# Gated recurrence, routed experts, expert mixture and quantised feed-forward layer

A Trainium2 kernel in raw Bass, and a series of changes to it. Each change is traced through the code, then its result is given.

The kernel first runs a 256-step gated recurrence over 16 sequences, in tiles of 128 rows, with PE, ACT and DVE handing each step on by counted semaphores while SP stores finished rows from the two halves of `hrow` to `rows_d`. DVE then routes every row, and 39 slot tiles of 256 rows go through the experts: Pool gathers rows, PE multiplies fp16 high and low parts, ACT and DVE form the hidden values, and Pool scatters results to `pairs_d`. SP brings these back through `o_in`, Pool adds them to `x1`, and a mixture stage and a quantised feed-forward stage follow in 8 groups of 512 rows. Meanwhile the later weights pass through the two slots of `stage`, counted by `mw_in` and `mw_used`. All ordering between engines is written by hand as increments and waits.

## The inputs

The reference program's inputs, by name, type and shape:

~~~text
x: float32 [16, 256, 256]
cond_1024: float32 [16, 256]
L0_cond_W: float32 [256, 512]
L0_cond_b: float32 [256]
L0_cond_alpha: float32 [256]
L0_ffn_gate_w: float32 [256, 8]
L0_ffn_gate_b: float32 [8]
L0_ffn_w1: float32 [8, 256, 1024]
L0_ffn_b1: float32 [8, 1024]
L0_ffn_w2: float32 [8, 1024, 256]
L0_ffn_b2: float32 [8, 256]
L1_cond_router_w: float32 [8, 256]
L1_cond_router_t_w: float32 [8, 256]
L1_cond_router_bias: float32 [8]
L1_cond_sw1: float32 [512, 256]
L1_cond_sw3: float32 [512, 256]
L1_cond_sw2: float32 [256, 512]
L1_cond_rw1: float32 [8, 128, 256]
L1_cond_rw2: float32 [8, 256, 128]
L1_ffn_w1: float32 [1024, 256]
L1_ffn_b1: float32 [1024]
L1_ffn_w2: float32 [256, 1024]
L1_ffn_b2: float32 [256]
~~~

## The kernel

This version passes the check below. Parts that the changes do not touch are left out, as marked.

~~~python
from contextlib import ExitStack
import concourse.bass as bass
from concourse import mybir
P = 128
BATCH, STEPS, D = 16, 256, 256
N = BATCH * STEPS
TILES = N // P
STEPS_PER_TILE = P // BATCH
DC = D // P
E = 8
F = 1024
FC = F // P
HS = 512
HSC = HS // P
GT = 4
GROUPS = TILES // GT
GN = GT * P
RING = 4
W_SCALE = 256.0
A_SCALE = 16.0
PRE_SCALE = W_SCALE
MAGIC = 12582912.0
ST = 256
SQ = ST // P
PAIRS = 2 * N
SLOT_TILES = (PAIRS + E * (ST - 1)) // ST
BLOCKS = SLOT_TILES * SQ
JOBS = 9
EPS_GATE = 1e-9
EPS_QUANT = 1e-8
FAR = 1e30
ALU = mybir.AluOpType
ACT = mybir.ActivationFunctionType
AX = mybir.AxisListType
# ... lines 35 to 39 left out
RMAX = bass.bass_isa.ReduceOp.max
HC = HSC + E
U_SHARED, U_ROUTED = 1, 1 + 2 * HSC
U_NEXT = U_ROUTED + E
U_OUT = U_NEXT + DC
U_PAIR = U_OUT + GT
UNITS = U_PAIR + GT * E // 2
PRE_UNITS = 1 + DC
YG = GT * (1 + E)
MIX_SCALE = W_SCALE * A_SCALE
LINKS = 24
V_SCALE = 4.0
OUT_SCALE = W_SCALE * V_SCALE
C_LANE, C_BLOCK = 0, P
C_TILE = C_BLOCK + BLOCKS
C_PAD = C_TILE + 2 * TILES
C_PART = C_PAD + BLOCKS
C_SLOT_TILE = C_PART + 1
C_TRI = C_SLOT_TILE + SLOT_TILES
CONSTS = C_TRI + P
def build_program(nc, zT, xn, h0T, WT, b_row, alphaT, gate_wT, gate_b, w1T, b1T, w2T, b2, rwT, rtwT, rbias,
                  sw1T, sw3T, sw2T, rw1T, rw2T, fw1n, fb1T, fw2n, fb2, const, rows_d, pairs_d, out):
    ctx = ExitStack()
    with ctx:
        def sb(name, shape, dt):
            return ctx.enter_context(nc.sbuf_tensor(name, shape, dt))
        def sem(name):
            return ctx.enter_context(nc.semaphore(name))
        ps = ctx.enter_context(nc.psum_tensor("ps", [P, 8, 512], F32))
        W = sb("W", [P, 2, E, 2, 2048], F16)
# ... lines 70 to 161 left out
        row_of = sb("row_of", [P, BLOCKS], U32)
        pair_of = sb("pair_of", [P, BLOCKS], U32)
        expert_of = sb("expert_of", [P, SLOT_TILES], I32)
        row_now = sb("row_now", [P, 2, SQ], U32)
        pair_now = sb("pair_now", [P, 2, SQ], U32)
        b1_now = sb("b1_now", [P, 2, FC], F32)
        w_scale = sb("w_scale", [P, 1], F32)
        inv = sb("inv", [P, 2], F32)
        neg_magic = sb("neg_magic", [P, 1], F32)
        sw = sb("sw", [P, FC + DC], F32)
        swr = sb("swr", [P, FC + DC], F32)
        fb1 = sb("fb1", [P, FC], F32)
        sc1 = sb("sc1", [P, FC], F32)
        imax = sb("imax", [P, FC, 4], F32)
        ymax = sb("ymax", [P, GROUPS], F32)
        pmax = sb("pmax", [P, 2], F32)
        gmax = sb("gmax", [P, 2], F32)
# ... lines 179 to 222 left out
        pair_idx = sem("pair_idx")
        b1_ready = sem("b1_ready")
        xg_in = [sem(f"xg_in{i}") for i in range(2)]
        xT_ps = sem("xT_ps")
        xT_ready = sem("xT_ready")
        out_ready = sem("out_ready")
        pairs_out = [sem(f"pairs_out{i}") for i in range(2)]
        mw_in = [sem(f"mw_in{i}") for i in range(2)]
        mw_used = sem("mw_used")
        x_in = [sem(f"x_in{i}") for i in range(2)]
        o_arrived = [sem(f"o_arrived{i}") for i in range(2)]
        x1_step = sem("x1_step")
        x1_ready = sem("x1_ready")
        mix_start = sem("mix_start")
        diag_ready = sem("diag_ready")
        bq2_in = sem("bq2_in")
# ... lines 239 to 291 left out
        def link(dve, ins):
            count["v"] += 1
            ins.then_inc(vchain, 1)
            dve.wait_ge(vchain, count["v"])
# ... lines 296 to 355 left out
            link(dve, dve.scalar_tensor_tensor(r, a, float(P), s1, ALU.mult, ALU.add))
            link(dve, dve.tensor_scalar(s1, a, TILES + 0.5, -float(N), ALU.is_gt, ALU.mult))
            link(dve, dve.tensor_tensor(row_of[:], r, s1, ALU.add))
            link(dve, dve.tensor_scalar(s2, a, 0.5, None, ALU.is_lt))
            link(dve, dve.tensor_tensor(s2, s2, cst[:, C_PAD:C_PAD + BLOCKS], ALU.mult))
            dve.scalar_tensor_tensor(pair_of[:], r, -float(P), s2, ALU.add, ALU.add).then_inc(route_done, 1)
        def psh(b):
            return ps[:, b].bitcast(F16)
        def bank_of(u):
            return u % 8
        def mix_groups(eng, mix):
            mix(0, 0)
            with eng.Fori(0, GROUPS // 2 - 1) as i:
                mix(2 * i + 1, 1)
                mix(2 * i + 2, 0)
            mix(GROUPS - 1, 1)
        def is_last(g):
            return isinstance(g, int) and g == GROUPS - 1
        def acc_index(p, q, j):
            return GT + 2 * GT * p + 4 * (q // 2) + 2 * j + q % 2
        def mixture_pe(pe):
# ... lines 377 to 405 left out
            def transposes(g, s):
                pe.wait_ge(xn_lo if s else xn_hi, g + 1)
                for k in range(DC):
                    for q in range(GT):
                        last = pe.transpose(psh(bank_of(U_NEXT + s))[:, k * GN + q * P:k * GN + (q + 1) * P],
                                            xsn[:, s, q * D + k * P:q * D + (k + 1) * P], identh[:])
                last.then_inc(unit, 1)
            pe.wait_ge(out_ready, SLOT_TILES)
            pe.wait_ge(mix_start, 1)
            for k in range(DC):
# ... lines 416 to 463 left out
        def mixture_act(act):
            def input_hi(g):
                act.wait_ge(x1_ready, g + 1)
                act.activation(xsn[:, 0], x1[:, bass.ds(GT * g, GT)].rearrange("p q d -> p (q d)"), ACT.Copy,
                               scale=A_SCALE).then_inc(xn_hi, 1)
# ... lines 469 to 475 left out
            def mix(g, buf):
# ... lines 477 to 489 left out
                for c in range(HC):
                    u = U_SHARED + 2 * c if c < HSC else U_ROUTED + c - HSC
                    act.wait_ge(unit, base + u + 1)
                    if c < HSC:
                        act.wait_ge(sa_used, HSC * g + max(c - 1, 0))
                        act.activation(v32[:, c % 2], ps[:, bank_of(u)], ACT.Tanh, scale=0.5 / MIX_SCALE)\
                           .then_inc(th_ready, 1)
# ... lines 497 to 508 left out
        def mixture_dve(dve):
            dve.wait_ge(l2_psum, SLOT_TILES)
            rep_b = [P, P // BATCH, BATCH]
            link(dve, dve.tensor_copy(h0rep[:, 0].rearrange("p (r b) -> p r b", b=BATCH), h0[:, 0:1].broadcast_to(rep_b)))
# ... lines 513 to 526 left out
            def mix(g, buf):
# ... lines 528 to 601 left out
                dve.tensor_reduce(ymax[:, bass.ds(g, 1)], y[:, bass.ds(GT * g, GT)].rearrange("p q d -> p (q d)"),
                                  AX.X, ALU.max).then_inc(ymax_in, 1)
            mix_groups(dve, mix)
        def psb(b, n=1):
            return ps[:, b:b + n].rearrange("p b n -> p (b n)").bitcast(BF16)
        def ffn_pe(pe):
            pe.wait_ge(y_acc, YG * GROUPS)
            pe.wait_ge(mw_used, 11)
            for k in range(DC):
                for c in range(FC):
# ... lines 612 to 635 left out
            pe.wait_ge(wt_cp, 5)
            pe.wait_ge(yq_T, GROUPS)
            def row_max(f):
                for n in range(4):
                    if not (isinstance(f, int) and f == 0):
                        pe.wait_ge(ia_mx, 4 * (f - 1) + n + 1)
                    for m in range(2):
                        for k in range(DC):
                            last = pe.matmul(ps[:, 2 * n + m], w1qT[:, k, bass.ds(f * P, P)],
                                             yqT[:, k, (2 * n + m) * GN:(2 * n + m + 1) * GN],
                                             start=(k == 0), stop=(k == DC - 1))
                    last.then_inc(ia_ps, 1)
            row_max(0)
            with pe.Fori(1, FC) as f:
                row_max(f)
            pe.wait_ge(ia_mx, 4 * FC)
            with pe.Fori(0, GROUPS) as g:
                for f in range(FC):
                    pe.wait_ge(hb_h, FC * g + max(f - 3, 0))
                    for k in range(DC):
                        last = pe.matmul(ps[:, f % 4], w1qT[:, k, f * P:(f + 1) * P], yqT[:, k, bass.ds(GN * g, GN)],
                                         start=(k == 0), stop=(k == DC - 1))
                    last.then_inc(hb_ps, 1)
                for q in range(GT):
                    if q == 0:
                        pe.wait_ge(ob_s, GT * g)
                    for f in range(FC):
                        if q == 0:
                            pe.wait_ge(hb_q, FC * g + f + 1)
                        last = pe.matmul(ps[:, 4 + q, 0:D], hq[:, f, q * P:(q + 1) * P], w2qT[:, f],
                                         start=(f == 0), stop=(f == FC - 1))
                    last.then_inc(ob_ps, 1)
        def ffn_act(act):
            for n in range(4):
                act.wait_ge(wt_ps, n + 1)
                dst = w1qT[:, n] if n < 2 else w2qT[:, FC // 2 * (n - 2):FC // 2 * (n - 1)].rearrange("p f d -> p (f d)")
                act.activation(dst, psb(n), ACT.Copy).then_inc(wt_cp, 1)
            act.wait_ge(wt_ps, 5)
            act.activation(rs2, ps[:, 4, 0:D], ACT.Copy).then_inc(wt_cp, 1)
            def transposed(g):
                act.wait_ge(yq_ps, g + 1)
                act.activation(yqT[:, :, g * GN:(g + 1) * GN], psb(5 + g % 2).rearrange("p (k n) -> p k n", k=DC),
                               ACT.Copy).then_inc(yq_T, 1)
            for g in range(GROUPS):
# ... lines 680 to 682 left out
                act.activation(yqn[:, (g % 2) * GT * D:(g % 2 + 1) * GT * D],
                               y[:, GT * g:GT * g + GT].rearrange("p q d -> p (q d)"), ACT.Relu,
                               bias=neg_magic[:]).then_inc(yq_n, 1)
                if g >= 1:
                    transposed(g - 1)
            transposed(GROUPS - 1)
            act.wait_ge(bq_ready, 1)
            with act.Fori(0, GROUPS) as g:
                for f in range(FC):
                    act.wait_ge(hb_ps, FC * g + f + 1)
                    act.wait_ge(hb_q, FC * g + max(f - 1, 0))
                    act.activation(v32[:, f % 2], ps[:, f % 4], ACT.Relu, scale=sc1[:, f:f + 1],
                                   bias=fb1[:, f:f + 1]).then_inc(hb_h, 1)
        pool_steps = [0]
        def then_pool(pool, ins):
            pool_steps[0] += 1
            ins.then_inc(pool_step, 1)
            pool.wait_ge(pool_step, pool_steps[0])
        def round_bias(dve, b, scale, r):
            link(dve, dve.reciprocal(r, scale))
            link(dve, dve.tensor_tensor(b, b, r, ALU.mult))
            link(dve, dve.tensor_scalar(b, b, MAGIC, MAGIC, ALU.add, ALU.subtract))
            return dve.tensor_tensor(b, b, scale, ALU.mult)
        def ffn_dve(dve):
            dve.wait_ge(ymax_in, GROUPS)
            link(dve, dve.memset(neg_magic[:], -MAGIC))
            dve.tensor_reduce(pmax[:, 0:1], ymax[:], AX.X, ALU.max).then_inc(mx_in, 1)
            dve.wait_ge(mx_out, 1)
            link(dve, dve.reciprocal(inv[:, 0:1], gmax[:, 0:1]))
# ... lines 712 to 719 left out
            def row_max(f):
                for n in range(4):
                    dve.wait_ge(ia_ps, 4 * f + n + 1)
                    dve.tensor_reduce(imax[:, f, n:n + 1], ps[:, 2 * n:2 * n + 2].rearrange("p b n -> p (b n)"),
                                      AX.X, ALU.max).then_inc(ia_mx, 1)
            with dve.Fori(0, FC) as f:
                row_max(f)
            dve.wait_ge(ia_mx, 4 * FC)
            dve.wait_ge(bq_ready, 1)
            link(dve, dve.tensor_reduce(hmax[:], imax[:], AX.X, ALU.max))
            link(dve, dve.tensor_tensor(hmax[:], hmax[:], sc1[:], ALU.mult))
            link(dve, dve.tensor_tensor(hmax[:], hmax[:], fb1[:], ALU.add))
            dve.tensor_reduce(pmax[:, 1:2], hmax[:], AX.X, ALU.max).then_inc(mx_in, 1)
            dve.wait_ge(mx_out, 2)
            link(dve, dve.reciprocal(inv[:, 1:2], gmax[:, 1:2]))
            dve.wait_ge(wt_cp, 5)
            link(dve, dve.tensor_scalar(rs2, rs2, gmax[:, 1:2], None, ALU.mult))
            dve.wait_ge(bq2_in, 16)
            round_bias(dve, bq2, rs2, vs[:, 0, 0:D]).then_inc(bq_ready, 1)
            with dve.Fori(0, GROUPS) as g:
                for f in range(FC):
                    dve.wait_ge(hb_h, FC * g + f + 1)
                    dve.tensor_scalar(v32[:, f % 2], v32[:, f % 2], inv[:, 1:2], 255.0, ALU.mult, ALU.min)\
                       .then_inc(hb_s, 1)
                    if f == 0:
                        dve.wait_ge(ob_ps, GT * g)
                    dve.wait_ge(hb_s, FC * g + f + 1)
                    dve.tensor_scalar(hq[:, f], v32[:, f % 2], MAGIC, MAGIC, ALU.add, ALU.subtract).then_inc(hb_q, 1)
                for q in range(GT):
                    dve.wait_ge(ob_ps, GT * g + q + 1)
                    dve.tensor_tensor(vs[:, q % 3, 0:D], ps[:, 4 + q, 0:D], rs2, ALU.mult).then_inc(ob_s, 1)
                    if q == 0:
                        dve.wait_ge(xb_ready, g + 1)
                    dve.wait_ge(ob_s, GT * g + q + 1)
                    dve.tensor_tensor(x1[:, GT * g + q], x1[:, GT * g + q], vs[:, q % 3, 0:D], ALU.add).then_inc(ob, 1)
        def ffn_pool(pool):
            def add_results(g, h, p):
                pool.wait_ge(x_in[p], 16 * h + 16)
                pool.wait_ge(o_arrived[p], 32 * h + 32)
                pool.tensor_tensor(o_in[:, p, 0], o_in[:, p, 0], o_in[:, p, 1], ALU.add).then_inc(x1_step, 1)
                pool.wait_ge(x1_step, g + 1)
                xg_ = x1[:, bass.ds(GT * g, GT)]
                pool.tensor_tensor(xg_, xg_, o_in[:, p, 0], ALU.add).then_inc(x1_ready, 1)
            for p in range(2):
                add_results(p, 0, p)
            for c in range(DC):
                pool.tensor_scalar(diag[:, c], ident[:], sw[:, FC + c:FC + c + 1], None, ALU.mult)\
                    .then_inc(diag_ready, 1)
            with pool.Fori(1, GROUPS // 2) as h:
                for p in range(2):
                    add_results(2 * h + p, h, p)
            pool.wait_ge(mx_in, 1)
            then_pool(pool, pool.partition_all_reduce(gmax[:, 0:1], pmax[:, 0:1], P, RMAX))
            then_pool(pool, pool.tensor_scalar(gmax[:, 0:1], gmax[:, 0:1], 1.0 / 3.0, EPS_QUANT, ALU.mult, ALU.max))
            pool.tensor_scalar(gmax[:, 0:1], gmax[:, 0:1], 1.0 / 255.0, None, ALU.mult).then_inc(mx_out, 1)
            pool.wait_ge(mx_in, 2)
            then_pool(pool, pool.partition_all_reduce(gmax[:, 1:2], pmax[:, 1:2], P, RMAX))
            pool.tensor_scalar(gmax[:, 1:2], gmax[:, 1:2], EPS_QUANT, 1.0 / 255.0, ALU.max, ALU.mult).then_inc(mx_out, 1)
            pool.wait_ge(bq_ready, 2)
            wide = bq2.rearrange("p (a d) -> p a d", a=1).broadcast_to([P, GT, D])
            with pool.Fori(0, GROUPS) as g:
                xg = x1[:, bass.ds(GT * g, GT)]
                pool.tensor_tensor(xg, xg, wide, ALU.add).then_inc(xb_ready, 1)
        def slot_tiles(eng, tile):
            for n in range(JOBS):
                tile(n, n // 2, n % 2)
            with eng.Fori(0, (SLOT_TILES - 2 - JOBS) // 2) as i:
                tile(2 * i + JOBS, i + JOBS // 2, 1)
                tile(2 * i + JOBS + 1, i + JOBS // 2 + 1, 0)
            for n in range(SLOT_TILES - 2, SLOT_TILES):
                tile(n, n // 2, n % 2)
        def is_tile(n, k):
            return isinstance(n, int) and n == k
        def experts_pe(pe):
            def transposes(n, m, p):
                pe.wait_ge(xg_in[p], 32 * m + 32)
                for s in range(2):
                    for k in range(DC):
                        for q in range(SQ):
                            c = (s * DC + k) * ST + q * P
                            last = pe.transpose(psh(6)[:, c:c + P], xg[:, p, q, (s * DC + k) * P:(s * DC + k + 1) * P],
                                                identh[:])
                last.then_inc(xT_ps, 1)
            pe.wait_ge(w_split, 96)
            pe.wait_ge(route_done, 1)
            transposes(0, 0, 0)
            def tile(n, m, p):
                e = pe.value_load(expert_of[0:1, bass.ds(n, 1)], min_val=0, max_val=E - 1)
                of_e = lambda a: a.rearrange("p a n -> p (a n)")
                pe.wait_ge(xT_ready, n + 1)
                for f in range(FC):
                    if not (is_tile(n, 0) and f < 4):
                        pe.wait_ge(l1_v, FC * n + f - 3)
                    for i, (a, b) in enumerate(((0, 0), (0, 1), (1, 0))):
                        for k in range(DC):
                            last = pe.matmul(ps[:, f % 4, 0:ST],
                                             of_e(W1[:, bass.ds(e, 1), a, k, f * P:(f + 1) * P]), xT[:, p, b, k],
                                             start=(i == 0 and k == 0), stop=(i == 2 and k == DC - 1))
                    last.then_inc(l1_psum, 1)
                if not is_tile(n, SLOT_TILES - 1):
                    transposes(n + 1, m + p, 1 - p)
                if not is_tile(n, 0):
                    pe.wait_ge(out_ready, n)
                for q in range(SQ):
                    pe.matmul(ps[:, 4 + q, 0:D], a_ones[:], of_e(b2s[:, bass.ds(e, 1)]), start=True, stop=False)
                for f in range(FC):
                    pe.wait_ge(l1_hid, FC * n + f + 1)
                    for i, (a, b) in enumerate(((0, 0), (1, 0), (0, 1))):
                        for q in range(SQ):
                            last = pe.matmul(ps[:, 4 + q, 0:D], hid[:, a, f, q * P:(q + 1) * P],
                                             of_e(W2[:, bass.ds(e, 1), b, f]), start=False,
                                             stop=(i == 2 and f == FC - 1))
                last.then_inc(l2_psum, 1)
            slot_tiles(pe, tile)
        def experts_act(act):
            def transposed(n, p):
                act.wait_ge(xT_ps, n + 1)
                act.activation(xT[:, p].rearrange("p s k n -> p (s k n)"), psh(6), ACT.Copy).then_inc(xT_ready, 1)
            def results(n, m, p):
                act.wait_ge(l2_psum, n + 1)
                if not is_tile(m, 0):
                    act.wait_ge(pairs_out[p], 32 * m)
                act.activation(obuf[:, p], ps[:, 4:4 + SQ, 0:D], ACT.Copy, scale=1.0 / (W_SCALE * A_SCALE))\
                   .then_inc(out_ready, 1)
            transposed(0, 0)
            def tile(n, m, p):
                if not is_tile(n, 0):
                    results(n - 1, m - 1 + p, 1 - p)
                for f in range(FC):
                    act.wait_ge(l1_psum, FC * n + f + 1)
                    if f == 0:
                        act.wait_ge(b1_ready, n + 1)
                    if not (is_tile(n, 0) and f < 4):
                        act.wait_ge(l1_hid, FC * n + f - 3)
                    act.activation(v4[:, f % 4], ps[:, f % 4, 0:ST], ACT.Relu, bias=b1_now[:, p, f:f + 1],
                                   scale=A_SCALE / W_SCALE).then_inc(l1_v, 1)
                if not is_tile(n, SLOT_TILES - 1):
                    transposed(n + 1, 1 - p)
            slot_tiles(act, tile)
            results(SLOT_TILES - 1, SLOT_TILES // 2, 0)
        def split_piece(dve, c):
            dve.wait_ge(mw_in[c % 2], 16 * (c // 2) + 16)
            hi, lo = l1w[:, 0, 1024 * c:1024 * (c + 1)], l1w[:, 1, 1024 * c:1024 * (c + 1)]
            link(dve, dve.tensor_scalar(hi, stage[:, c % 2], W_SCALE, None, ALU.mult))
            dve.scalar_tensor_tensor(lo, stage[:, c % 2], W_SCALE, hi, ALU.mult, ALU.subtract).then_inc(mw_used, 1)
        def ffn_rows(c):
            a, n = (4 * c, 4) if c < 2 else (FC + c - 2, 1)
# ... lines 867 to 875 left out
        def quantise_piece(pool, c):
            pool.wait_ge(wm_ready, c + 1)
            r, st = ffn_rows(c)
            for k in range(r.stop - r.start):
                then_pool(pool, pool.tensor_scalar(st[:, k], st[:, k], swr[:, r.start + k:r.start + k + 1], None, ALU.mult))
            st = stage[:, (7 + c) % 2]
            then_pool(pool, pool.tensor_scalar(st, st, -128.0, 127.0, ALU.max, ALU.min))
            then_pool(pool, pool.tensor_scalar(st, st, MAGIC, None, ALU.add))
            pool.tensor_scalar(wq_n[:, c // 2, 1024 * (c % 2):1024 * (c % 2) + 1024], st, MAGIC, None, ALU.subtract)\
                .then_inc(mw_used, 1)
            pool.wait_ge(mw_used, 7 + c + 1)
        def experts_dve(dve):
            def tile(n, m, p):
                for f in range(FC):
                    dve.wait_ge(l1_v, FC * n + f + 1)
                    if f == 0 and not is_tile(n, 0):
                        dve.wait_ge(l2_psum, n)
                    dve.tensor_copy(hid[:, 0, f], v4[:, f % 4]).then_inc(split0, 1)
                    dve.wait_ge(split0, FC * n + f + 1)
                    dve.tensor_tensor(hid[:, 1, f], v4[:, f % 4], hid[:, 0, f], ALU.subtract).then_inc(l1_hid, 1)
                if isinstance(n, int):
                    if n < 4:
                        for c in range(2 * n, min(2 * n + 2, 7)):
                            split_piece(dve, c)
                    elif n < 8:
                        scale_piece(dve, n - 4)
                    if n == 3:
                        link(dve, dve.tensor_scalar(rw_s[:, 0], rw[:], W_SCALE, None, ALU.mult))
                        link(dve, dve.scalar_tensor_tensor(rw_s[:, 1], rw[:], W_SCALE, rw_s[:, 0], ALU.mult,
                                                           ALU.subtract))
            slot_tiles(dve, tile)
        def experts_pool(pool):
            def row_indices(n, m, p):
                if not is_tile(m, 0):
                    pool.wait_ge(xg_in[p], 32 * m)
                    pool.wait_ge(xT_ps, n - 1)
                pool.tensor_copy(row_now[:, p], row_of[:, bass.ds(SQ * n, SQ)]).then_inc(row_idx, 1)
                pool.wait_ge(row_idx, n + 1)
            def gather(p):
                for q in range(SQ):
                    pool.indirect_dma_start(out=xg[:, p, q], out_offset=None, in_=rows_d,
                                            in_offset=bass.IndirectOffsetOnAxis(ap=row_now[:, p, q:q + 1], axis=0))\
                        .then_inc(xg_in[p], 16)
            def pair_indices(n, m, p):
                if not is_tile(m, 0):
                    pool.wait_ge(pairs_out[p], 32 * m)
                pool.tensor_copy(pair_now[:, p], pair_of[:, bass.ds(SQ * n, SQ)]).then_inc(pair_idx, 1)
                pool.wait_ge(pair_idx, n + 1)
                pool.wait_ge(out_ready, n + 1)
            def scatter(p):
                for q in range(SQ):
                    pool.indirect_dma_start(out=pairs_d, in_=obuf[:, p, q], in_offset=None,
                                            out_offset=bass.IndirectOffsetOnAxis(ap=pair_now[:, p, q:q + 1], axis=0))\
                        .then_inc(pairs_out[p], 16)
            def expert(n):
                return pool.value_load(expert_of[0:1, bass.ds(n, 1)], min_val=0, max_val=E - 1)
            def bias(n, p, e):
                if not is_tile(n, 0) and not is_tile(n, 1):
                    pool.wait_ge(l1_v, FC * n - FC)
                pool.tensor_copy(b1_now[:, p], b1s[:, bass.ds(e, 1)].rearrange("p a n -> p (a n)")).then_inc(b1_ready, 1)
                pool.wait_ge(b1_ready, n + 1)
            pool.wait_ge(route_done, 1)
            pool.wait_ge(row_out[0], 16 * (TILES // 2 + 1))
            pool.wait_ge(row_out[1], 16 * TILES // 2)
            for n in range(2):
                row_indices(n, 0, n)
                gather(n)
            bias(0, 0, expert(0))
            def tile(n, m, p):
                more = not (isinstance(n, int) and n >= SLOT_TILES - 2)
                if more:
                    row_indices(n + 2, m + 1, p)
                if not is_tile(n, 0):
                    pair_indices(n - 1, m - 1 + p, 1 - p)
                if not is_tile(n, SLOT_TILES - 1):
                    e = expert(n + 1)
                if more:
                    gather(p)
                if not is_tile(n, 0):
                    scatter(1 - p)
                if not is_tile(n, SLOT_TILES - 1):
                    bias(n + 1, 1 - p, e)
                if isinstance(n, int) and 5 <= n < JOBS:
                    quantise_piece(pool, n - 5)
            slot_tiles(pool, tile)
            pair_indices(SLOT_TILES - 1, SLOT_TILES // 2, 0)
            scatter(0)
        block = ctx.enter_context(nc.Block())
        @block.sync
        def _(sp):
            sp.dma_start(wst, WT).then_inc(w_in, 16)
            sp.dma_start(h0[:], h0T).then_inc(w_in, 16)
            sp.dma_start(alpha[:], alphaT).then_inc(w_in, 16)
# ... lines 969 to 974 left out
            sp.dma_start(b2st[32:33], b2).then_inc(small_in, 16)
            sp.dma_start(gb_row[:], gate_b.broadcast_to([P, E])).then_inc(small_in, 16)
            sp.dma_start(b1s[:], b1T).then_inc(small_in, 16)
            sp.dma_start(rw[:], rwT).then_inc(small_in, 16)
            sp.dma_start(rtw[:], rtwT).then_inc(small_in, 16)
            sp.dma_start(rb_row[:], rbias.broadcast_to([P, E])).then_inc(small_in, 16)
            sp.dma_start(fb1[:], fb1T).then_inc(small_in, 16)
            sp.dma_start(cst, const).then_inc(small_in, 16)
            def keep_rows(i, j):
                sp.wait_ge(row_cp, 2 * RING * i + 2 * j + 2)
                sp.dma_start(rows_d[bass.ds(P * RING * i + P * j, P)], hrow[:, j % 2]).then_inc(row_out[j % 2], 16)
            def next_z(i, j):
                sp.wait_ge(u_ready, 32 * i + 8 * j + 8)
                sp.dma_start(z[:, j], zT[:, RING * i + j + RING]).then_inc(z_in[j], 16)
            with sp.Fori(0, TILES // RING - 1) as i:
                for j in range(RING):
                    keep_rows(i, j)
                    next_z(i, j)
            for j in range(RING):
                keep_rows(TILES // RING - 1, j)
            keep_rows(TILES // RING, 0)
            pieces = [sw1T, sw3T, sw2T, rw1T[:, 0:1], rw1T[:, 1:2], rw2T[:, 0:E // 2], rw2T[:, E // 2:],
                      fw1n[:, 0:FC // 2], fw1n[:, FC // 2:], fw2n[:, 0:1], fw2n[:, 1:2]]
            sp.wait_ge(w_split, 96)
            for c, piece in enumerate(pieces):
                if c >= 2:
                    sp.wait_ge(mw_used, c - 1)
                sp.dma_start(stage[:, c % 2].rearrange("p (c n) -> p c n", c=piece.shape[1]), piece)\
                  .then_inc(mw_in[c % 2], 16)
            pairs_in = pairs_d[0:PAIRS].rearrange("(k j p) d -> p k j d", k=2, p=P)
            sp.wait_ge(l2_psum, SLOT_TILES)
            sp.dma_start(x1[:, 0:GT], xn[:, 0:GT]).then_inc(x_in[0], 16)
            sp.wait_ge(pairs_out[0], 16 * (SLOT_TILES + 1))
            sp.wait_ge(pairs_out[1], 16 * (SLOT_TILES - 1))
            def results(g, p):
                for k in range(2):
                    sp.dma_start(o_in[:, p, k], pairs_in[:, k, bass.ds(GT * g, GT)]).then_inc(o_arrived[p], 16)
            results(0, 0)
            sp.dma_start(x1[:, GT:2 * GT], xn[:, GT:2 * GT]).then_inc(x_in[1], 16)
            results(1, 1)
            sp.dma_start(bq2, fb2.broadcast_to([P, D])).then_inc(bq2_in, 16)
            with sp.Fori(1, GROUPS // 2) as h:
                for p in range(2):
                    sp.wait_ge(x1_ready, 2 * h + p - 1)
                    sp.dma_start(x1[:, bass.ds(2 * GT * h + GT * p, GT)], xn[:, bass.ds(2 * GT * h + GT * p, GT)])\
                      .then_inc(x_in[p], 16)
                    results(2 * h + p, p)
            with sp.Fori(0, GROUPS) as g:
                sp.wait_ge(ob, GT * g + GT)
                sp.dma_start(out[:, bass.ds(GT * g, GT)], x1[:, bass.ds(GT * g, GT)]).then_inc(out_done, 16)
            sp.wait_ge(out_done, 16 * GROUPS)
        @block.gpsimd
        def _(pool):
            pool.memset(b_mat, 0.0).then_inc(const0, 1)
            pool.memset(hring[:, 1], 0.0).then_inc(const0, 1)
            pool.memset(b2s[:], 0.0).then_inc(idents, 1)
            pool.memset(a_ones[:], A_SCALE).then_inc(idents, 1)
            for e in range(E):
                pool.memset(prio[:, e:e + 1], float(E - e)).then_inc(idents, 1)
            pool.memset(ident[:], 0.0).then_inc(idents, 1)
            pool.wait_ge(idents, 11)
            pool.affine_select(out=ident[:], in_=ident[:], compare_op=ALU.not_equal, fill=1.0, base=0,
                               pattern=[[-1, P]], channel_multiplier=1).then_inc(idents, 1)
            pool.wait_ge(idents, 12)
            pool.tensor_copy(identh[:], ident[:]).then_inc(idents, 1)
            pool.tensor_copy(identb[:], ident[:]).then_inc(idents, 1)
            pool.memset(sums[:], 0.0).then_inc(idents, 1)
            pool.memset(w_scale[:], W_SCALE).then_inc(idents, 1)
            pool.memset(ones16, 1.0).then_inc(idents, 1)
            def load(e, c):
                src = (w1T, w2T)[c // 2][bass.ds(e, 1)].rearrange("a p n -> p (a n)")
                pool.dma_start(stage[:, c % 2], src[:, 1024 * (c % 2):1024 * (c % 2) + 1024]).then_inc(piece_in[c % 2], 16)
            def split(e, c):
                st, n = stage[:, c % 2], slice(1024 * (c % 2), 1024 * (c % 2) + 1024)
                hi, lo = (W[:, c // 2, bass.ds(e, 1), s, n].rearrange("p a n -> p (a n)") for s in range(2))
                done = 12 * e + 3 * c
                pool.wait_ge(piece_in[c % 2], 32 * e + 16 * (c // 2) + 16)
                pool.tensor_tensor(st, st, w_scale[:].broadcast_to([P, 1024]), ALU.mult).then_inc(w_split, 1)
                pool.wait_ge(w_split, done + 1)
                pool.tensor_copy(hi, st).then_inc(w_split, 1)
                pool.wait_ge(w_split, done + 2)
                pool.tensor_tensor(lo, st, hi, ALU.subtract).then_inc(w_split, 1)
                pool.wait_ge(w_split, done + 3)
            pool.wait_ge(idents, 17)
            load(0, 0)
            load(0, 1)
            with pool.Fori(0, E - 1) as e:
                for c in range(4):
                    split(e, c)
                    load(e + c // 2, (c + 2) % 4)
            for c in range(4):
                split(E - 1, c)
                if c < 2:
                    load(E - 1, c + 2)
            pool.wait_ge(small_in, 144)
            for n, r in enumerate((0, 32)):
                pool.tensor_scalar(b2st[r:r + 1], b2st[r:r + 1], W_SCALE, None, ALU.mult).then_inc(b2_ready, 1)
                pool.wait_ge(b2_ready, 2 * n + 1)
                pool.tensor_copy(b2s[r:r + 1], b2st[r:r + 1]).then_inc(b2_ready, 1)
                pool.wait_ge(b2_ready, 2 * n + 2)
            pool.tensor_tensor(b2s[32:33], b2st[32:33], b2s[32:33], ALU.subtract).then_inc(b2_ready, 1)
            pool.wait_ge(b2_ready, 5)
            pool.tensor_copy(tri, cst[:, C_TRI:CONSTS]).then_inc(b2_ready, 1)
            pool.wait_ge(b2_ready, 6)
            pool.tensor_copy(cst16[:], cst[:, 0:C_PAD]).then_inc(b2_ready, 1)
            pool.wait_ge(b2_ready, 7)
            pool.tensor_scalar(b1s[:], b1s[:], A_SCALE, None, ALU.mult).then_inc(b2_ready, 1)
            pool.wait_ge(b2_ready, 8)
            experts_pool(pool)
            ffn_pool(pool)
        @block.scalar
        def _(act):
            def rows_copy(J2, j, s):
                if s == 0:
                    act.wait_ge(row_out[j % 2], 16 * J2)
                act.activation(hrow[:, j % 2, s * D:(s + 1) * D], psh(4)[:, s * D:(s + 1) * D], ACT.Copy)\
                   .then_inc(row_cp, 1)
            def step(i, s):
                j, c = s // STEPS_PER_TILE, (s % STEPS_PER_TILE) * BATCH
                act.wait_ge(pre_ready, 32 * i + s + 1)
                act.activation(gate[:], ps[:, 2 * (j % 2):2 * (j % 2) + 2, c:c + BATCH], ACT.Tanh,
                               scale=0.5 / PRE_SCALE).then_inc(gate_ready, 1)
                act.wait_ge(u_ready, 32 * i + s + 1)
                act.activation(hring[:, j % 2, 0, :, c:c + BATCH], u[:], ACT.Tanh, scale=0.5).then_inc(hi_ready, 1)
                act.activation(h32[:], u[:], ACT.Tanh, scale=0.5).then_inc(h32_ready, 1)
                part = s % STEPS_PER_TILE
                if part in (3, 4):
                    if part == 3:
                        act.wait_ge(row_ps, RING * i + j + 1)
                    rows_copy(2 * i + j // 2, j, part - 3)
            with act.Fori(0, TILES // RING) as i:
                for s in range(RING * STEPS_PER_TILE):
                    step(i, s)
            act.wait_ge(row_ps, TILES + 1)
            for s in range(2):
                rows_copy(TILES // 2, 0, s)
            experts_act(act)
            mixture_act(act)
            ffn_act(act)
        @block.vector
        def _(dve):
            dve.memset(ones[:], 1.0).then_inc(prep, 1)
            dve.memset(leak[:], 1.0).then_inc(prep, 1)
            dve.wait_ge(w_in, 64)
            dve.wait_ge(prep, 2)
            dve.tensor_scalar(wh_hi, wst[:, 0:2], W_SCALE, None, ALU.mult).then_inc(prep, 1)
            dve.tensor_scalar(wz, wst[:, 2:4], PRE_SCALE, None, ALU.mult).then_inc(prep, 1)
            dve.tensor_scalar(b_mat, b_mat, PRE_SCALE, None, ALU.mult).then_inc(prep, 1)
            dve.tensor_scalar(alpha[:], alpha[:], -2.0, 2.0, ALU.mult, ALU.add).then_inc(prep, 1)
            dve.wait_ge(prep, 6)
            dve.scalar_tensor_tensor(wh_lo, wst[:, 0:2], W_SCALE, wh_hi, ALU.mult, ALU.subtract).then_inc(prep, 1)
            for c in range(DC):
                dve.tensor_scalar(leak[:, c], leak[:, c], alpha[:, c:c + 1], None, ALU.mult).then_inc(prep, 1)
            dve.wait_ge(gw_in, 16)
            dve.tensor_scalar(gw_s[:, 0], gw[:], W_SCALE, None, ALU.mult).then_inc(prep, 1)
            dve.wait_ge(prep, 10)
            dve.scalar_tensor_tensor(gw_s[:, 1], gw[:], W_SCALE, gw_s[:, 0], ALU.mult, ALU.subtract).then_inc(prep, 1)
            h_hi, h_lo = hring[:, 1, 0, :, P - BATCH:P], hring[:, 1, 1, :, P - BATCH:P]
            dve.wait_ge(const0, 2)
            dve.tensor_copy(h_hi, h0[:]).then_inc(prep, 1)
            dve.tensor_tensor(hleak[:], h0[:], leak[:], ALU.mult).then_inc(hleak_ready, 1)
            dve.wait_ge(prep, 12)
            dve.tensor_tensor(h_lo, h0[:], h_hi, ALU.subtract).then_inc(lo_ready, 1)
            def step(i, s):
                j, c = s // STEPS_PER_TILE, (s % STEPS_PER_TILE) * BATCH
                if s % STEPS_PER_TILE == 0:
                    dve.wait_ge(z_in[j], 16 * i + 16)
                dve.wait_ge(gate_ready, 32 * i + s + 1)
                dve.scalar_tensor_tensor(gz[:], gate[:], 1.0, z[:, j, :, c:c + BATCH], ALU.add, ALU.mult)\
                   .then_inc(gz_ready, 1)
                dve.wait_ge(gz_ready, 32 * i + s + 1)
                dve.wait_ge(hleak_ready, 32 * i + s + 1)
                dve.tensor_tensor(u[:], gz[:], hleak[:], ALU.add).then_inc(u_ready, 1)
                dve.wait_ge(h32_ready, 32 * i + s + 1)
                dve.tensor_tensor(hring[:, j % 2, 1, :, c:c + BATCH], h32[:], hring[:, j % 2, 0, :, c:c + BATCH],
                                  ALU.subtract).then_inc(lo_ready, 1)
                dve.tensor_tensor(hleak[:], h32[:], leak[:], ALU.mult).then_inc(hleak_ready, 1)
            with dve.Fori(0, TILES // RING) as i:
                for s in range(RING * STEPS_PER_TILE):
                    step(i, s)
            dve.wait_ge(b2_ready, 8)
            route(dve)
            experts_dve(dve)
            mixture_dve(dve)
            ffn_dve(dve)
        @block.tensor
        def _(pe):
# ... lines 1162 to 1181 left out
            def step(i, s, last_tile=False):
                j, c = s // STEPS_PER_TILE, (s % STEPS_PER_TILE) * BATCH
                half, b = j % 2, 2 * (j % 2)
                part = s % STEPS_PER_TILE
                prev, pc = (half, c - BATCH) if part else (1 - half, P - BATCH)
                pe.wait_ge(hi_ready, 32 * i + s)
                for w in (wh_hi, wh_lo):
                    for m in range(DC):
                        for k in range(DC):
                            pe.matmul(ps[:, b + m, c:c + BATCH], w[:, k, m * P:(m + 1) * P],
                                      hring[:, prev, 0, k, pc:pc + BATCH], start=False, stop=False, skip_group_check=True)
                pe.wait_ge(lo_ready, 32 * i + s + 1)
                for m in range(DC):
                    for k in range(DC):
                        last = pe.matmul(ps[:, b + m, c:c + BATCH], wh_hi[:, k, m * P:(m + 1) * P],
                                         hring[:, prev, 1, k, pc:pc + BATCH], start=False, stop=(k == DC - 1),
                                         skip_group_check=True)
                last.then_inc(pre_ready, 1)
                if part < 3 * DC and not last_tile:
                    if part == 0:
                        pe.wait_ge(z_in[(j + 1) % RING], 16 * i + (32 if j == RING - 1 else 16))
                    z_part((j + 1) % RING, part)
                if part == 1:
                    rows(1 - half)
                if part == 6:
                    logits(1 - half, E * RING * i + E * j)
            pe.wait_ge(prep, 12)
            pe.wait_ge(z_in[0], 16)
            pe.wait_ge(idents, 13)
            for part in range(3 * DC):
                z_part(0, part)
# ... lines 1213 to 1240 left out
_INS = ['zT', 'xn', 'h0T', 'WT', 'b_row', 'alphaT', 'gate_wT', 'gate_b', 'w1T', 'b1T', 'w2T', 'b2', 'rwT', 'rtwT', 'rbias',
        'sw1T', 'sw3T', 'sw2T', 'rw1T', 'rw2T', 'fw1n', 'fb1T', 'fw2n', 'fb2', 'const']
def kernel(x, cond_1024, L0_cond_W, L0_cond_b, L0_cond_alpha, L0_ffn_gate_w, L0_ffn_gate_b, L0_ffn_w1, L0_ffn_b1,
# ... lines 1244 to 1289 left out
    args = [nc.dram_tensor(f"in_{n}", arrays[n].shape, F32, kind="ExternalInput").ap() for n in _INS]
    args.append(nc.dram_tensor("rows", (N + P, 2 * D), F16).ap())
    args.append(nc.dram_tensor("pairs", (PAIRS + SLOT_TILES * ST, D), F32).ap())
    args.append(nc.dram_tensor("out", (P, TILES, D), F32, kind="ExternalOutput").ap())
# ... lines 1294 to 1298 left out
~~~

## The check

Each version is built for the chip and then run in the instruction-level simulator with its race detector on. The run must end, and the outputs must be finite and agree with the reference within bounds. A version can fail by a data race (a PSUM bank conflict among them), a semaphore race, a deadlock, NaN or inf, wrong values, a read of memory that it has not written, or a refusal by the build. The simulator fills memory that was never written with NaN and refuses most reads of bytes that still belong to an earlier tile.

## Change 1, to the kernel above

~~~diff
--- before.py
+++ after.py
@@ -756,10 +756,10 @@
             def add_results(g, h, p):
                 pool.wait_ge(x_in[p], 16 * h + 16)
                 pool.wait_ge(o_arrived[p], 32 * h + 32)
-                pool.tensor_tensor(o_in[:, p, 0], o_in[:, p, 0], o_in[:, p, 1], ALU.add).then_inc(x1_step, 1)
+                xg_ = x1[:, bass.ds(GT * g, GT)]
+                pool.tensor_tensor(xg_, xg_, o_in[:, p, 0], ALU.add).then_inc(x1_step, 1)
                 pool.wait_ge(x1_step, g + 1)
-                xg_ = x1[:, bass.ds(GT * g, GT)]
-                pool.tensor_tensor(xg_, xg_, o_in[:, p, 0], ALU.add).then_inc(x1_ready, 1)
+                pool.tensor_tensor(xg_, xg_, o_in[:, p, 1], ALU.add).then_inc(x1_ready, 1)
             for p in range(2):
                 add_results(p, 0, p)
             for c in range(DC):
~~~

The change makes `add_results` add `o_in[:, p, 0]` and then `o_in[:, p, 1]` straight into the `x1` group, instead of summing the two halves inside `o_in` first. Two things are to be checked: whether the wait on `x1_step` orders the second `x1` addition after the first, and whether `x1_ready` still follows the last read of `o_in[:, p]` before SP refills it.

The first addition, `pool.tensor_tensor(xg_, xg_, o_in[:, p, 0], ALU.add)`, carries `.then_inc(x1_step, 1)`, and `add_results` is called once for each g from 0 to 7. After call g the counter stands at g + 1, which is what `pool.wait_ge(x1_step, g + 1)` asks before the second addition on the same `xg_` is issued. The second addition therefore reads a finished first sum. The inputs were awaited before both, on `x_in[p]` at `16 * h + 16` and `o_arrived[p]` at `32 * h + 32`.

`x1_ready` sits on the addition that reads `o_in[:, p, 1]`, and the reader of `o_in[:, p, 0]` has completed before that one starts. SP refills buffer p for group g = 2h + p behind `sp.wait_ge(x1_ready, 2 * h + p - 1)`. That count, g - 1, covers group g - 2, the previous user of the buffer. `input_hi` waits for `x1_ready` at g + 1, so it sees both terms. Only the fp32 rounding order differs.

Verdict: it passes the check.

Result: the version passed the check.

## Change 2, on top of change 1

~~~diff
--- before.py
+++ after.py
@@ -165,7 +165,6 @@
         row_now = sb("row_now", [P, 2, SQ], U32)
         pair_now = sb("pair_now", [P, 2, SQ], U32)
         b1_now = sb("b1_now", [P, 2, FC], F32)
-        w_scale = sb("w_scale", [P, 1], F32)
         inv = sb("inv", [P, 2], F32)
         neg_magic = sb("neg_magic", [P, 1], F32)
         sw = sb("sw", [P, FC + DC], F32)
@@ -883,7 +882,6 @@
             then_pool(pool, pool.tensor_scalar(st, st, MAGIC, None, ALU.add))
             pool.tensor_scalar(wq_n[:, c // 2, 1024 * (c % 2):1024 * (c % 2) + 1024], st, MAGIC, None, ALU.subtract)\
                 .then_inc(mw_used, 1)
-            pool.wait_ge(mw_used, 7 + c + 1)
         def experts_dve(dve):
             def tile(n, m, p):
                 for f in range(FC):
@@ -905,61 +903,48 @@
                                                            ALU.subtract))
             slot_tiles(dve, tile)
         def experts_pool(pool):
-            def row_indices(n, m, p):
+            def gather(n, m, p):
                 if not is_tile(m, 0):
                     pool.wait_ge(xg_in[p], 32 * m)
                     pool.wait_ge(xT_ps, n - 1)
                 pool.tensor_copy(row_now[:, p], row_of[:, bass.ds(SQ * n, SQ)]).then_inc(row_idx, 1)
                 pool.wait_ge(row_idx, n + 1)
-            def gather(p):
                 for q in range(SQ):
                     pool.indirect_dma_start(out=xg[:, p, q], out_offset=None, in_=rows_d,
                                             in_offset=bass.IndirectOffsetOnAxis(ap=row_now[:, p, q:q + 1], axis=0))\
                         .then_inc(xg_in[p], 16)
-            def pair_indices(n, m, p):
+            def scatter(n, m, p):
                 if not is_tile(m, 0):
                     pool.wait_ge(pairs_out[p], 32 * m)
                 pool.tensor_copy(pair_now[:, p], pair_of[:, bass.ds(SQ * n, SQ)]).then_inc(pair_idx, 1)
                 pool.wait_ge(pair_idx, n + 1)
                 pool.wait_ge(out_ready, n + 1)
-            def scatter(p):
                 for q in range(SQ):
                     pool.indirect_dma_start(out=pairs_d, in_=obuf[:, p, q], in_offset=None,
                                             out_offset=bass.IndirectOffsetOnAxis(ap=pair_now[:, p, q:q + 1], axis=0))\
                         .then_inc(pairs_out[p], 16)
-            def expert(n):
-                return pool.value_load(expert_of[0:1, bass.ds(n, 1)], min_val=0, max_val=E - 1)
-            def bias(n, p, e):
+            def bias(n, p):
+                e = pool.value_load(expert_of[0:1, bass.ds(n, 1)], min_val=0, max_val=E - 1)
                 if not is_tile(n, 0) and not is_tile(n, 1):
                     pool.wait_ge(l1_v, FC * n - FC)
                 pool.tensor_copy(b1_now[:, p], b1s[:, bass.ds(e, 1)].rearrange("p a n -> p (a n)")).then_inc(b1_ready, 1)
-                pool.wait_ge(b1_ready, n + 1)
             pool.wait_ge(route_done, 1)
             pool.wait_ge(row_out[0], 16 * (TILES // 2 + 1))
             pool.wait_ge(row_out[1], 16 * TILES // 2)
-            for n in range(2):
-                row_indices(n, 0, n)
-                gather(n)
-            bias(0, 0, expert(0))
+            gather(0, 0, 0)
+            gather(1, 0, 1)
+            bias(0, 0)
             def tile(n, m, p):
-                more = not (isinstance(n, int) and n >= SLOT_TILES - 2)
-                if more:
-                    row_indices(n + 2, m + 1, p)
+                if not (isinstance(n, int) and n >= SLOT_TILES - 2):
+                    gather(n + 2, m + 1, p)
                 if not is_tile(n, 0):
-                    pair_indices(n - 1, m - 1 + p, 1 - p)
+                    scatter(n - 1, m - 1 + p, 1 - p)
                 if not is_tile(n, SLOT_TILES - 1):
-                    e = expert(n + 1)
-                if more:
-                    gather(p)
-                if not is_tile(n, 0):
-                    scatter(1 - p)
-                if not is_tile(n, SLOT_TILES - 1):
-                    bias(n + 1, 1 - p, e)
+                    bias(n + 1, 1 - p)
                 if isinstance(n, int) and 5 <= n < JOBS:
                     quantise_piece(pool, n - 5)
             slot_tiles(pool, tile)
-            pair_indices(SLOT_TILES - 1, SLOT_TILES // 2, 0)
-            scatter(0)
+            scatter(SLOT_TILES - 1, SLOT_TILES // 2, 0)
         block = ctx.enter_context(nc.Block())
         @block.sync
         def _(sp):
@@ -1039,7 +1024,6 @@
             pool.tensor_copy(identh[:], ident[:]).then_inc(idents, 1)
             pool.tensor_copy(identb[:], ident[:]).then_inc(idents, 1)
             pool.memset(sums[:], 0.0).then_inc(idents, 1)
-            pool.memset(w_scale[:], W_SCALE).then_inc(idents, 1)
             pool.memset(ones16, 1.0).then_inc(idents, 1)
             def load(e, c):
                 src = (w1T, w2T)[c // 2][bass.ds(e, 1)].rearrange("a p n -> p (a n)")
@@ -1049,13 +1033,12 @@
                 hi, lo = (W[:, c // 2, bass.ds(e, 1), s, n].rearrange("p a n -> p (a n)") for s in range(2))
                 done = 12 * e + 3 * c
                 pool.wait_ge(piece_in[c % 2], 32 * e + 16 * (c // 2) + 16)
-                pool.tensor_tensor(st, st, w_scale[:].broadcast_to([P, 1024]), ALU.mult).then_inc(w_split, 1)
+                pool.tensor_scalar(st, st, W_SCALE, None, ALU.mult).then_inc(w_split, 1)
                 pool.wait_ge(w_split, done + 1)
                 pool.tensor_copy(hi, st).then_inc(w_split, 1)
                 pool.wait_ge(w_split, done + 2)
                 pool.tensor_tensor(lo, st, hi, ALU.subtract).then_inc(w_split, 1)
                 pool.wait_ge(w_split, done + 3)
-            pool.wait_ge(idents, 17)
             load(0, 0)
             load(0, 1)
             with pool.Fori(0, E - 1) as e:
~~~

The change removes `w_scale`, the `idents` wait and Pool's own waits on `b1_ready` and `mw_used`, and issues each gather and scatter directly after its indices. Two things are to be checked: whether every access to `b1_now` and `wq_n` stays ordered without those two waits, and whether every remaining wait on `idents` is met and sufficient with one increment fewer.

`bias` fills `b1_now[:, p]` and increments `b1_ready`; ACT reads it in tile n behind `act.wait_ge(b1_ready, n + 1)`. The next write to that half is for tile n + 2, behind `pool.wait_ge(l1_v, FC * n - FC)`, which then asks 8(n + 1) and so counts every activation of tile n. The Trainium skill (TensorE: Matmul & The Clock Gate) makes each Q7 core a strict FIFO, so a later copy's increment cannot stand in for an earlier one. `quantise_piece` writes four disjoint blocks of `wq_n`, and `pe.wait_ge(mw_used, 11)` needs all seven split and four quantise increments. Neither removed wait carried either ordering. `gather` and `scatter` keep every wait of the index and transfer parts that they join.

On `idents`, `b2s` and `a_ones` give 2, `prio` 8 and `ident` 1, which makes 11. `affine_select` makes 12, `identh` 13, and `identb`, `sums` and `ones16` bring it to 16. The printed waits that remain ask 11, 12 and 13, all counted ahead of the removed memset. Pool no longer waits for `identb`, `sums` and `ones16`, but its later increments, such as those of `w_split`, still follow them on each core's FIFO. The scaling in `split` now takes `W_SCALE` as an immediate, so it needs no memset.

Verdict: it passes the check.

Result: the version passed the check.

## Change 3, on top of change 2

~~~diff
--- before.py
+++ after.py
@@ -882,6 +882,7 @@
             then_pool(pool, pool.tensor_scalar(st, st, MAGIC, None, ALU.add))
             pool.tensor_scalar(wq_n[:, c // 2, 1024 * (c % 2):1024 * (c % 2) + 1024], st, MAGIC, None, ALU.subtract)\
                 .then_inc(mw_used, 1)
+            pool.wait_ge(mw_used, 7 + c + 1)
         def experts_dve(dve):
             def tile(n, m, p):
                 for f in range(FC):
@@ -928,6 +929,7 @@
                 if not is_tile(n, 0) and not is_tile(n, 1):
                     pool.wait_ge(l1_v, FC * n - FC)
                 pool.tensor_copy(b1_now[:, p], b1s[:, bass.ds(e, 1)].rearrange("p a n -> p (a n)")).then_inc(b1_ready, 1)
+                pool.wait_ge(b1_ready, n + 1)
             pool.wait_ge(route_done, 1)
             pool.wait_ge(row_out[0], 16 * (TILES // 2 + 1))
             pool.wait_ge(row_out[1], 16 * TILES // 2)
@@ -978,7 +980,7 @@
             for j in range(RING):
                 keep_rows(TILES // RING - 1, j)
             keep_rows(TILES // RING, 0)
-            pieces = [sw1T, sw3T, sw2T, rw1T[:, 0:1], rw1T[:, 1:2], rw2T[:, 0:E // 2], rw2T[:, E // 2:],
+            pieces = [sw1T, sw3T, sw2T, rw1T[:, :, 0:F // 2], rw1T[:, :, F // 2:], rw2T[:, 0:E // 2], rw2T[:, E // 2:],
                       fw1n[:, 0:FC // 2], fw1n[:, FC // 2:], fw2n[:, 0:1], fw2n[:, 1:2]]
             sp.wait_ge(w_split, 96)
             for c, piece in enumerate(pieces):
~~~

The change restores Pool's waits on `mw_used` and `b1_ready`, and cuts the two `rw1T` pieces along the last axis instead of the second. Two things are to be checked: whether the order in which the two pieces land in `l1w` through `stage` and `split_piece` is the order its readers index, and whether each new piece fills `stage[:, c % 2]` exactly under the rearranged view.

`pieces` puts the two `rw1T` parts at c = 3 and c = 4, and `split_piece` scales part c and writes it unpermuted to `l1w` columns `1024 * c:1024 * (c + 1)`. In the version it starts from, columns 3072 to 4095 held row 0 of `rw1T` and columns 4096 to 5119 held row 1. Now part 3 holds columns 0 to 511 of row 0 and then of row 1, and part 4 holds columns 512 to 1023 of row 0 and then of row 1. So `l1w` 3584 to 4095 carries row 1, and 4096 to 4607 carries row 0. The diff alters no reader of `l1w`, and those readers gave right values with whole rows. Half of these weights now stand where the readers expect the other row and the other half of the columns.

Each new part has `piece.shape[1]` = 2 and 512 columns, so the view of `stage[:, c % 2]` is 2 by 512, and all 1024 elements are written. Nothing is refused or left unwritten. High and low parts move together, so the outputs stay finite and are wrong in value.

Verdict: it gives wrong values.

Result: the version gave wrong values.

~~~text
output 0 (16, 256, 256): relative error 1.372e-01 (under 2e-2 is asked for); farthest at (13, 27, 80): 230.66500854492188 for 103.87445831298828
~~~

## Change 4, to the kernel above

~~~diff
--- before.py
+++ after.py
@@ -359,6 +359,8 @@
             link(dve, dve.tensor_scalar(s2, a, 0.5, None, ALU.is_lt))
             link(dve, dve.tensor_tensor(s2, s2, cst[:, C_PAD:C_PAD + BLOCKS], ALU.mult))
             dve.scalar_tensor_tensor(pair_of[:], r, -float(P), s2, ALU.add, ALU.add).then_inc(route_done, 1)
+        def is_tile(n, k):
+            return isinstance(n, int) and n == k
         def psh(b):
             return ps[:, b].bitcast(F16)
         def bank_of(u):
@@ -649,15 +651,16 @@
             with pe.Fori(1, FC) as f:
                 row_max(f)
             pe.wait_ge(ia_mx, 4 * FC)
-            with pe.Fori(0, GROUPS) as g:
+            def group(g):
                 for f in range(FC):
-                    pe.wait_ge(hb_h, FC * g + max(f - 3, 0))
+                    if not (is_tile(g, 0) and f < 4):
+                        pe.wait_ge(hb_h, FC * g + f - 3)
                     for k in range(DC):
                         last = pe.matmul(ps[:, f % 4], w1qT[:, k, f * P:(f + 1) * P], yqT[:, k, bass.ds(GN * g, GN)],
                                          start=(k == 0), stop=(k == DC - 1))
                     last.then_inc(hb_ps, 1)
                 for q in range(GT):
-                    if q == 0:
+                    if q == 0 and not is_tile(g, 0):
                         pe.wait_ge(ob_s, GT * g)
                     for f in range(FC):
                         if q == 0:
@@ -665,6 +668,9 @@
                         last = pe.matmul(ps[:, 4 + q, 0:D], hq[:, f, q * P:(q + 1) * P], w2qT[:, f],
                                          start=(f == 0), stop=(f == FC - 1))
                     last.then_inc(ob_ps, 1)
+            group(0)
+            with pe.Fori(1, GROUPS) as g:
+                group(g)
         def ffn_act(act):
             for n in range(4):
                 act.wait_ge(wt_ps, n + 1)
@@ -687,12 +693,16 @@
                     transposed(g - 1)
             transposed(GROUPS - 1)
             act.wait_ge(bq_ready, 1)
-            with act.Fori(0, GROUPS) as g:
+            def group(g):
                 for f in range(FC):
                     act.wait_ge(hb_ps, FC * g + f + 1)
-                    act.wait_ge(hb_q, FC * g + max(f - 1, 0))
+                    if not (is_tile(g, 0) and f < 2):
+                        act.wait_ge(hb_q, FC * g + f - 1)
                     act.activation(v32[:, f % 2], ps[:, f % 4], ACT.Relu, scale=sc1[:, f:f + 1],
                                    bias=fb1[:, f:f + 1]).then_inc(hb_h, 1)
+            group(0)
+            with act.Fori(1, GROUPS) as g:
+                group(g)
         pool_steps = [0]
         def then_pool(pool, ins):
             pool_steps[0] += 1
@@ -736,12 +746,12 @@
             link(dve, dve.tensor_scalar(rs2, rs2, gmax[:, 1:2], None, ALU.mult))
             dve.wait_ge(bq2_in, 16)
             round_bias(dve, bq2, rs2, vs[:, 0, 0:D]).then_inc(bq_ready, 1)
-            with dve.Fori(0, GROUPS) as g:
+            def group(g):
                 for f in range(FC):
                     dve.wait_ge(hb_h, FC * g + f + 1)
                     dve.tensor_scalar(v32[:, f % 2], v32[:, f % 2], inv[:, 1:2], 255.0, ALU.mult, ALU.min)\
                        .then_inc(hb_s, 1)
-                    if f == 0:
+                    if f == 0 and not is_tile(g, 0):
                         dve.wait_ge(ob_ps, GT * g)
                     dve.wait_ge(hb_s, FC * g + f + 1)
                     dve.tensor_scalar(hq[:, f], v32[:, f % 2], MAGIC, MAGIC, ALU.add, ALU.subtract).then_inc(hb_q, 1)
@@ -752,6 +762,9 @@
                         dve.wait_ge(xb_ready, g + 1)
                     dve.wait_ge(ob_s, GT * g + q + 1)
                     dve.tensor_tensor(x1[:, GT * g + q], x1[:, GT * g + q], vs[:, q % 3, 0:D], ALU.add).then_inc(ob, 1)
+            group(0)
+            with dve.Fori(1, GROUPS) as g:
+                group(g)
         def ffn_pool(pool):
             def add_results(g, h, p):
                 pool.wait_ge(x_in[p], 16 * h + 16)
@@ -788,8 +801,6 @@
                 tile(2 * i + JOBS + 1, i + JOBS // 2 + 1, 0)
             for n in range(SLOT_TILES - 2, SLOT_TILES):
                 tile(n, n // 2, n % 2)
-        def is_tile(n, k):
-            return isinstance(n, int) and n == k
         def experts_pe(pe):
             def transposes(n, m, p):
                 pe.wait_ge(xg_in[p], 32 * m + 32)
@@ -935,8 +946,8 @@
                 pool.tensor_copy(b1_now[:, p], b1s[:, bass.ds(e, 1)].rearrange("p a n -> p (a n)")).then_inc(b1_ready, 1)
                 pool.wait_ge(b1_ready, n + 1)
             pool.wait_ge(route_done, 1)
-            pool.wait_ge(row_out[0], 16 * (TILES // 2 + 1))
-            pool.wait_ge(row_out[1], 16 * TILES // 2)
+            pool.wait_ge(row_out[0], 16 * (TILES // 2 + 1) + 1)
+            pool.wait_ge(row_out[1], 16 * TILES // 2 + 1)
             for n in range(2):
                 row_indices(n, 0, n)
                 gather(n)
@@ -1027,6 +1038,8 @@
         def _(pool):
             pool.memset(b_mat, 0.0).then_inc(const0, 1)
             pool.memset(hring[:, 1], 0.0).then_inc(const0, 1)
+            for h in range(2):
+                pool.memset(hrow[:, h], 0.0).then_inc(row_out[h], 1)
             pool.memset(b2s[:], 0.0).then_inc(idents, 1)
             pool.memset(a_ones[:], A_SCALE).then_inc(idents, 1)
             for e in range(E):
@@ -1086,7 +1099,7 @@
         def _(act):
             def rows_copy(J2, j, s):
                 if s == 0:
-                    act.wait_ge(row_out[j % 2], 16 * J2)
+                    act.wait_ge(row_out[j % 2], 16 * J2 + 1)
                 act.activation(hrow[:, j % 2, s * D:(s + 1) * D], psh(4)[:, s * D:(s + 1) * D], ACT.Copy)\
                    .then_inc(row_cp, 1)
             def step(i, s):
~~~

The change peels group 0 from the last feed-forward loops with adjusted waits, moves `is_tile` up, and clears `hrow` on Pool with an extra `row_out` increment and thresholds raised by one. Two things are to be checked: whether each raised `row_out` threshold implies both the memset and all counted DMAs, and whether the `hb_h` and `hb_q` waits still cover each reuse of `ps` and `v32`.

`row_out[h]` starts with the memset's 1, and each `keep_rows` transfer adds 16. `rows_copy` waits for `16 * J2 + 1`, where J2 transfers from that half precede it; the next one waits on the `row_cp` of this copy and cannot have started. The threshold is therefore the whole sum issued so far, and at J2 = 0 it is the memset alone. Pool's waits ask 16 · 17 + 1 = 273 and 256 + 1 = 257, the complete totals of 17 and 16 transfers plus one. Each raised threshold needs every part.

In the PE `group`, bank `f % 4` was last read four activations earlier, at `hb_h` count 8g + f - 3, also across the group boundary because `FC` is 8. That is the count awaited. For g = 0 and f < 4, `pe.wait_ge(ia_mx, 4 * FC)` has freed the banks. ACT reuses `v32[:, f % 2]` after two steps, at `hb_q` count 8g + f - 1, again the printed wait. The other waits skipped in group 0 asked for zero, so they ordered nothing.

Verdict: it passes the check.

Result: the version passed the check.

## Change 5, to the kernel above

~~~diff
--- before.py
+++ after.py
@@ -1027,6 +1027,8 @@
         def _(pool):
             pool.memset(b_mat, 0.0).then_inc(const0, 1)
             pool.memset(hring[:, 1], 0.0).then_inc(const0, 1)
+            for h in range(2):
+                pool.memset(hrow[:, h], 0.0).then_inc(row_out[h], 1)
             pool.memset(b2s[:], 0.0).then_inc(idents, 1)
             pool.memset(a_ones[:], A_SCALE).then_inc(idents, 1)
             for e in range(E):
~~~

The change adds a Pool memset of each half of `hrow` that increments `row_out[h]` by one, and leaves every wait on `row_out` as it was. Two things are to be checked: whether the memset is ordered before the first `rows_copy` write to the same half, and whether a `row_out` threshold in multiples of 16 still implies that every counted DMA has completed.

`rows_copy(0, j, 0)` waits for `row_out[j % 2]` at `16 * J2` = 0, so this semaphore does not order the memset before the first copy. Another path does. The `hrow` memsets precede the `idents` increments on Pool's FIFO, PE passes `pe.wait_ge(idents, 13)` before its steps, and ACT's steps wait on `pre_ready`. The memset is done before the copy.

The count is the trouble. After the memset `row_out[0]` is 1, and the first `keep_rows` transfer of half 0 takes it from 1 to 17. When ACT returns to that half in the third tile, J2 = 1 and the wait asks for 16, reached after 15 of the transfer's 16 increments. The Trainium skill (DMA: Bandwidth & Descriptors) says that each engine adds one when its own share lands, so one engine may still be moving 8 of the 128 partitions out of `hrow[:, 0]` while ACT overwrites them. Half 1 has the same shortfall one tile later, and Pool's waits for 272 and 256 each miss one increment as well. ACT's wait on half 0 is met first.

Verdict: it fails with a semaphore race.

Result: the version failed with a semaphore race.

~~~text
SemaphoreRace: Activation (I-1367) waits for semaphore $111 row_out0 >= 16, which can be met part-way through SP (I-87) (incremented it to 17): on hardware the wait may pass before all of it has landed.
~~~

## Change 6, on top of change 2

~~~diff
--- before.py
+++ after.py
@@ -228,7 +228,7 @@
         pairs_out = [sem(f"pairs_out{i}") for i in range(2)]
         mw_in = [sem(f"mw_in{i}") for i in range(2)]
         mw_used = sem("mw_used")
-        x_in = [sem(f"x_in{i}") for i in range(2)]
+        x_in = sem("x_in")
         o_arrived = [sem(f"o_arrived{i}") for i in range(2)]
         x1_step = sem("x1_step")
         x1_ready = sem("x1_ready")
@@ -753,7 +753,7 @@
                     dve.tensor_tensor(x1[:, GT * g + q], x1[:, GT * g + q], vs[:, q % 3, 0:D], ALU.add).then_inc(ob, 1)
         def ffn_pool(pool):
             def add_results(g, h, p):
-                pool.wait_ge(x_in[p], 16 * h + 16)
+                pool.wait_ge(x_in, 16 * g + 16)
                 pool.wait_ge(o_arrived[p], 32 * h + 32)
                 xg_ = x1[:, bass.ds(GT * g, GT)]
                 pool.tensor_tensor(xg_, xg_, o_in[:, p, 0], ALU.add).then_inc(x1_step, 1)
@@ -882,6 +882,7 @@
             then_pool(pool, pool.tensor_scalar(st, st, MAGIC, None, ALU.add))
             pool.tensor_scalar(wq_n[:, c // 2, 1024 * (c % 2):1024 * (c % 2) + 1024], st, MAGIC, None, ALU.subtract)\
                 .then_inc(mw_used, 1)
+            pool.wait_ge(mw_used, 7 + c + 1)
         def experts_dve(dve):
             def tile(n, m, p):
                 for f in range(FC):
@@ -928,6 +929,7 @@
                 if not is_tile(n, 0) and not is_tile(n, 1):
                     pool.wait_ge(l1_v, FC * n - FC)
                 pool.tensor_copy(b1_now[:, p], b1s[:, bass.ds(e, 1)].rearrange("p a n -> p (a n)")).then_inc(b1_ready, 1)
+                pool.wait_ge(b1_ready, n + 1)
             pool.wait_ge(route_done, 1)
             pool.wait_ge(row_out[0], 16 * (TILES // 2 + 1))
             pool.wait_ge(row_out[1], 16 * TILES // 2)
@@ -988,21 +990,21 @@
                   .then_inc(mw_in[c % 2], 16)
             pairs_in = pairs_d[0:PAIRS].rearrange("(k j p) d -> p k j d", k=2, p=P)
             sp.wait_ge(l2_psum, SLOT_TILES)
-            sp.dma_start(x1[:, 0:GT], xn[:, 0:GT]).then_inc(x_in[0], 16)
+            sp.dma_start(x1[:, 0:GT], xn[:, 0:GT]).then_inc(x_in, 16)
             sp.wait_ge(pairs_out[0], 16 * (SLOT_TILES + 1))
             sp.wait_ge(pairs_out[1], 16 * (SLOT_TILES - 1))
             def results(g, p):
                 for k in range(2):
                     sp.dma_start(o_in[:, p, k], pairs_in[:, k, bass.ds(GT * g, GT)]).then_inc(o_arrived[p], 16)
             results(0, 0)
-            sp.dma_start(x1[:, GT:2 * GT], xn[:, GT:2 * GT]).then_inc(x_in[1], 16)
+            sp.dma_start(x1[:, GT:2 * GT], xn[:, GT:2 * GT]).then_inc(x_in, 16)
             results(1, 1)
             sp.dma_start(bq2, fb2.broadcast_to([P, D])).then_inc(bq2_in, 16)
             with sp.Fori(1, GROUPS // 2) as h:
                 for p in range(2):
                     sp.wait_ge(x1_ready, 2 * h + p - 1)
                     sp.dma_start(x1[:, bass.ds(2 * GT * h + GT * p, GT)], xn[:, bass.ds(2 * GT * h + GT * p, GT)])\
-                      .then_inc(x_in[p], 16)
+                      .then_inc(x_in, 16)
                     results(2 * h + p, p)
             with sp.Fori(0, GROUPS) as g:
                 sp.wait_ge(ob, GT * g + GT)
~~~

The change replaces the two `x_in` semaphores with one counted by group, and restores Pool's waits on `mw_used` and `b1_ready`. Two things are to be checked: whether `x_in` reaching `16 * g + 16` implies that group `g` of `x1` has fully landed while another load may be in flight, and whether the restored waits are always reached by increments already due.

SP issues `sp.dma_start(x1[:, 0:GT], xn[:, 0:GT])` and later the load of `x1[:, GT:2 * GT]`, both now adding 16 to `x_in`. Between them stand the `pairs_out` waits and `results(0, 0)`; nothing there waits for the first load or for Pool's wait on `x_in`. Pool's `add_results(0, 0, 0)` waits for `x_in` at 16. With both loads in flight, eight increments of each reach 16 while half of group 0 is missing. In the loop SP waits for `x1_ready` at g - 1 only, so neighbouring loads overlap again. The wait breaks at group 0, where the second load's increments are not held behind Pool's wait.

On a chip the add is still covered: by the Trainium skill (DMA: Bandwidth & Descriptors), each engine's `o_arrived` increment lands after its earlier writes, and these 128-partition transfers use all 16 engines. The rule broken is the check's rule on the semaphore.

The restored waits hold. `b1_ready` gets its n + 1 from the copies issued, and `scatter` of tile 4, awaiting `out_ready` at 5, puts all seven splits before the first quantise.

Verdict: it fails with a semaphore race.

Result: the version failed with a semaphore race.

~~~text
SemaphoreRace: SP (I-201) increments semaphore 137:x_in from 16 to 32 and is not ordered after Pool (I-1103)'s wait for it >= 16, which can be met by SP (I-196) (incremented it to 16) and also by this update: on hardware the wait may pass after either.
~~~
